# A change to a kernel

A Trainium2 kernel in raw Bass. Each change is traced through the code before it is run; then its result is given, and at the end why.

## The inputs

From the reference program:

~~~python
kernel_name = 'mk_adaln_attn_ffn_d1_seqx_r8_4dcc5e'
~~~

The reference program's inputs, by name, type and shape:

~~~text
x: float32 [2, 512, 128]
cond_1024: float32 [2, 128]
L0_cond_Wx: float32 [128, 512]
L0_cond_Wh: float32 [128, 512]
L0_cond_b: float32 [512]
L0_attn_W_qkv: float32 [128, 384]
L0_attn_b_qkv: float32 [384]
L0_attn_ln_w: float32 [128]
L0_attn_ln_b: float32 [128]
L0_cond2_W_z: float32 [128, 128]
L0_cond2_U_z: float32 [128, 128]
L0_cond2_C_z: float32 [128, 128]
L0_cond2_b_z: float32 [128]
L0_cond2_W_r: float32 [128, 128]
L0_cond2_U_r: float32 [128, 128]
L0_cond2_C_r: float32 [128, 128]
L0_cond2_b_r: float32 [128]
L0_cond2_W: float32 [128, 128]
L0_cond2_U: float32 [128, 128]
L0_cond2_C: float32 [128, 128]
L0_cond2_b: float32 [128]
L0_ffn_gate: float32 [128, 8]
L0_ffn_W1: float32 [8, 128, 256]
L0_ffn_b1: float32 [8, 256]
L0_ffn_W2: float32 [8, 256, 128]
L0_ffn_b2: float32 [8, 128]
~~~

## The kernel

This version passes the check below. Parts that the changes do not touch are left out, as marked.

~~~python
from contextlib import ExitStack
import concourse.bass as bass
from concourse import mybir
F32 = mybir.dt.float32
BF16 = mybir.dt.bfloat16
FP16 = mybir.dt.float16
ALU = mybir.AluOpType
ACT = mybir.ActivationFunctionType
AX = mybir.AxisListType
D = 128
SPAN = 32
LN_EPS = 1e-5
NE, HID = 8, 256
EULER = 2.718281828459045
HSCALE = 4096.0
GRID = 1.5 * 2.0 ** 24
PARTS_W, PARTS_H = 3, 2
PROD_FIRST = [(2, 0), (1, 0), (0, 0)]
PROD_SECOND = [(1, 1), (0, 1)]
PROD_X = [(2, 0), (1, 1), (0, 2), (1, 0), (0, 1), (0, 0)]
def adaln_kernel(nc: bass.Bass, t_in, out: bass.AP):
    B, T, _ = t_in["x"].shape
    C = SPAN
    NCH = T // C
    SEG = 2 * C
    NSEG = T // SEG
    LAG = 12
    FIRST = C + LAG
    R = C * B
    TOK = T * B
    NT = TOK // 128
    TILE = 128 // B
    KH = HID // 128
    HALF = 512
    assert TILE == SEG and KH == 2
    LH = 0
    GH = LH + 4 * D
    QKV = GH + 3 * D
    NSTATE = QKV + 3 * D
    LX = NSTATE
    GX = LX + 4 * D
    NW = GX + 3 * D
    SCORE_SCALE = 1.0 / float(D * SPAN) ** 0.5
    with ExitStack() as ctx:
        def sb(name, shape, dt=F32):
            return ctx.enter_context(nc.sbuf_tensor(name, shape, dt))
        def pb(name, shape=(128, 512)):
            return ctx.enter_context(nc.psum_tensor(name, list(shape), F32))
        def sem(name):
            return ctx.enter_context(nc.semaphore(name))
        wall = sb("wall", [128, NW])
        wrest = sb("wrest", [128, NW])
        wparts = sb("wparts", [128, PARTS_W, NW], BF16)
        cw = sb("cw", [128, 3 * D])
        condT = sb("condT", [128, B])
        xrows = sb("xrows", [R, NCH, D])
        xrest = sb("xrest", [128, TOK])
        xTparts = sb("xTparts", [128, 3, TOK + R], BF16)
        xchunk = sb("xchunk", [128, 3, R], BF16)
        ident = sb("ident", [128, 128])
        lnw = sb("lnw", [R, D])
        lnb = sb("lnb", [R, D])
        bqk = sb("bqk", [128, 2])
        bv = sb("bv", [2 * R, D])
        bias_in = sb("bias_in", [B, 7 * D])
        bias_sum = sb("bias_sum", [B, 7 * D])
        bias_rest = sb("bias_rest", [B, 7 * D])
        bias_p = sb("bias_p", [B, 7 * D], BF16)
        bias_rows = sb("bias_rows", [128, 7 * D], BF16)
        onehot = sb("onehot", [128, C, B], BF16)
        batch_rows = sb("batch_rows", [B, C * 2, B])
        mask = sb("mask", [128, R])
        neghalf = sb("neghalf", [R, 1])
        lstm_h = [sb(f"lstm_h{p}", [128, SEG + 1, B, 3], FP16) for p in range(PARTS_H)]
        l_gates = sb("l_gates", [128, 3, B, 3])
        l_g = sb("l_g", [128, B, 3])
# ... lines 77 to 82 left out
        wneg = sb("wneg", [128, 2, 2 * D], BF16)
# ... lines 84 to 126 left out
        p_a = pb("p_a")
# ... lines 128 to 131 left out
        def lstm_pre(c, g):
            return g_pre[c] if g == 3 else ifo_pre[c][:, :, g, :]
        zc_pre = [p[:, 0:2 * R].rearrange("p (t g b) -> p t g b", g=2, b=B) for p in p_zc]
        xT_bank = [p_a, p_b]
        p_vz, p_same = p_rg[1], p_zc[1]
        def expert_banks(last):
            return (p_lstm[0], p_lstm[1]) if last else (p_a, p_b)
        tail_banks = p_lstm + p_rg
        tail_out_banks = p_zc
        lstm_w_in = sem("lstm_w_in")
        rest_w_in = sem("rest_w_in")
        cond_in = sem("cond_in")
        small_in = sem("small_in")
        SMALL = 8
        x_in = sem("x_in")
        ffn_in = sem("ffn_in")
        x2_saved = sem("x2_saved")
        stored = sem("stored")
        pool_step = sem("pool_step")
        dve_step = sem("dve_step")
        ident_ready = sem("ident_ready")
        batch_rows_ready = sem("batch_rows_ready")
        consts_ready = sem("consts_ready")
        same_pre = sem("same_pre")
        mask_same = sem("mask_same")
        mask_ready = sem("mask_ready")
        xT_pre = sem("xT_pre")
        xT_ready = sem("xT_ready")
        vz_pre = sem("vz_pre")
        first_pre = sem("first_pre")
        bias_ready = sem("bias_ready")
        lstm_w_ready = sem("lstm_w_ready")
        rest_w_ready = sem("rest_w_ready")
        seg_sems = []
        def seg_sem(name):
            seg_sems.append(sem(name))
            return seg_sems[-1]
        lstm_h1_ready = seg_sem("lstm_h1_ready")
        lstm_h2_ready = seg_sem("lstm_h2_ready")
# ... lines 171 to 231 left out
        tail_gT_pre = sem("tail_gT_pre")
        tail_gT_ready = sem("tail_gT_ready")
        tail_hid_pre = sem("tail_hid_pre")
        tail_hid_ready = sem("tail_hid_ready")
        tail_eo_pre = sem("tail_eo_pre")
        tail_acc_ready = sem("tail_acc_ready")
        block = ctx.enter_context(nc.Block())
        def w(part, col):
            return wparts[:, part, col:col + D]
        def seg_end(eng, n):
            eng.drain().then_inc(seg_done, 1)
            eng.wait_ge(seg_go, n + 1)
            eng.sem_inc(seg_entered, 1)
        def lstm_place(i):
            return i // C, i % C
        def gru_place(i):
            t = i - C - LAG + SEG
            return t // C % 2, t % C
        def before(i):
            return i if i else SEG
        def attentions(first, last):
            return [(C, 0)] if first else [(0, -1)] if last else [(0, -1), (C, 0)]
        def gru_steps(first, last):
            return range(FIRST, SEG) if first else range(C + LAG) if last else range(SEG)
        def expert_work(first, last):
            if first:
                return {}
            work = [("gates", 0, 0), ("bias", 0, 0)]
            for e in range(NE):
                work += [("hidden", e, j) for j in range(KH)] + [("out", e, j) for j in range(KH)]
            if last:
                steps = range(1, C + LAG)
            else:
                steps = list(range(LAG, C)) + [C + LAG] + list(range(C + LAG + 2, SEG))
            return dict(zip(steps, work))
        LOGITS = C + LAG + 1
        GATE_STEPS = {i: j for j, i in enumerate([LOGITS + 1, LOGITS + 2, LOGITS + 3] + list(range(LOGITS + 5, LOGITS + 16)))}
        @block.sync
        def _(sp):
            def load(dst, src, s):
                sp.dma_start(dst, src).then_inc(s, 16)
            load(wall[:, LX:LX + 4 * D], t_in["L0_cond_Wx"], lstm_w_in)
            load(wall[:, LH:LH + 4 * D], t_in["L0_cond_Wh"], lstm_w_in)
            load(wall[:, QKV:QKV + 3 * D], t_in["L0_attn_W_qkv"], rest_w_in)
            for g, n in enumerate(("L0_cond2_U_r", "L0_cond2_U_z", "L0_cond2_U")):
                load(wall[:, GH + g * D:GH + (g + 1) * D], t_in[n], rest_w_in)
            for g, n in enumerate(("L0_cond2_W_r", "L0_cond2_W_z", "L0_cond2_W")):
                load(wall[:, GX + g * D:GX + (g + 1) * D], t_in[n], rest_w_in)
            load(gate_w[:, :], t_in["L0_ffn_gate"], ffn_in)
            load(w1[:, :, :], t_in["L0_ffn_W1"].rearrange("e d h -> d e h"), ffn_in)
            load(w2[:, :, :, :], t_in["L0_ffn_W2"].rearrange("e (k p) d -> p e k d", p=128), ffn_in)
            sp.dma_start(b1[:, :, :], t_in["L0_ffn_b1"].rearrange("e (k p) -> p e k", p=128),
                         allow_slow_non_contiguous=True).then_inc(ffn_in, 16)
            load(b2[:, :], t_in["L0_ffn_b2"], ffn_in)
            def end_segment(n):
                sp.wait_ge(seg_done, 4 * (n + 1))
                sp.sem_inc(seg_clearing, 1)
                sp.sem_clear(range(seg_sems[0].num, seg_sems[-1].num + 1))
                sp.drain().then_inc(seg_go, 1)
            def save_x2(n, first, last):
                for k, (_, c) in enumerate(attentions(first, last)):
                    sp.wait_ge(x2_ready, k + 1)
                    half = c % 2 * R
                    sp.dma_start(x2all[half:half + R, bass.ds(n + 1 + c, 1), :].rearrange("r n d -> r (n d)"),
                                 x2rows[:, :]).then_inc(x2_saved, 16)
            def slot(n):
                return x2all[:, bass.ds(n - 1, 1), :].rearrange("r n d -> r (n d)")
            save_x2(0, True, False)
            end_segment(0)
            with sp.Fori(1, NSEG) as n:
                sp.wait_ge(x2_saved, 16 * (2 * n - 1))
                sp.dma_start(acc[:, :], slot(n)).then_inc(acc_in, 16)
                save_x2(n, False, False)
                sp.wait_ge(acc_ready, NE + 1)
                sp.dma_start(slot(n), acc[:, :]).then_inc(acc_saved, 16)
                sp.wait_ge(acc_saved, 16)
                end_segment(n)
            save_x2(NSEG, False, True)
            def store(lo, hi):
                for b in range(B):
                    sp.dma_start(out[b, lo * TILE:hi * TILE, :].rearrange("(k t) d -> t k d", t=TILE),
                                 x2all[b:128:B, lo + 1:hi + 1, :]).then_inc(stored, 16)
            store(0, NT - 2)
            sp.wait_ge(acc_ready, NE + 1)
            store(NT - 2, NT - 1)
            sp.wait_ge(tail_acc_ready, NE + 1)
            store(NT - 1, NT)
            sp.wait_ge(stored, 16 * 3 * B)
        @block.gpsimd
        def _(pool):
# ... lines 322 to 342 left out
            pool.memset(xTparts[:, :, TOK:], 0.0)
            pool.memset(gathered[:, :, :], 0.0)
            pool.memset(x2all[:, 0, :], 0.0)
            pool.memset(gates[:, :], 0.0)
            pool.memset(euler[:, :], EULER)
            pool.memset(l_gates[:, :, :, :], 0.0)
            pool.memset(l_c[:, :, :], 0.0)
            pool.memset(l_g[:, :, :], 0.0)
            pool.memset(g_mul[:, :, :], 0.0)
            pool.memset(g_add[:, :, :], 0.0).then_inc(pool_step, 1)
            pool.wait_ge(pool_step, 7)
            pool.memset(lstm_h[0][:, :, :, 0], -HSCALE)
            pool.memset(g_rh1[:, :, 1], -1.0)
            pool.memset(g_mul[:, :, 4:6], 1.0)
            pool.memset(g_add[:, :, 4], GRID)
            pool.memset(g_add[:, :, 5], -GRID)
            pool.memset(g_add[:, :, 1], HSCALE).then_inc(consts_ready, 1)
            pool.wait_ge(consts_ready, 1)
            pool.wait_ge(mask_same, 1)
            pool.affine_select(out=mask[0:R, :], in_=mask[0:R, :], compare_op=ALU.is_gt, fill=0.0, base=0,
                               pattern=[[-1, R]], channel_multiplier=1).then_inc(mask_ready, 1)
            pool.affine_select(out=mask[R:2 * R, :], in_=mask[R:2 * R, :], compare_op=ALU.is_ge, fill=0.0, base=0,
                               pattern=[[1, R]], channel_multiplier=-1).then_inc(mask_ready, 1)
            def segment(n, first, last):
                atts = attentions(first, last)
                def residual(k):
                    if k:
                        pool.wait_ge(x2_ready, k)
                    pool.tensor_tensor(xln[:, :], xrows[:, bass.ds(2 * n + atts[k][1], 1), :].rearrange("r n d -> r (n d)"),
                                       lnb[:, :], ALU.add).then_inc(xln_ready, 1)
                    pool.wait_ge(xln_ready, k + 1)
                def next_inputs(k):
                    if k:
                        pool.wait_ge(lstm_in_used, k)
                    pool.tensor_copy(xchunk[:, :, :], xTparts[:, :, bass.ds((2 * n + 1 + k) * R, R)]).then_inc(xchunk_ready, 1)
                def inv_std(k):
                    pool.wait_ge(var_ready, k + 1)
                    pool.tensor_tensor(rstd[:, :], var_eps[:, :], neghalf[:, :], ALU.pow).then_inc(rstd_ready, 1)
                    pool.wait_ge(rstd_ready, k + 1)
                def gather(lo, hi, step):
                    pool.tensor_copy(gathered[:, step:step + hi - lo, :], gru_hf[:, lo + 1:hi + 1, :, 3]).then_inc(gathering, 1)
                if not first:
                    pool.tensor_copy(tile_h[:, :], gathered[:, :, :].rearrange("p t b -> p (t b)")).then_inc(tile_moved, 1)
                    pool.wait_ge(tile_moved, 1)
                    gather(FIRST, SEG, 0)
                if not last:
                    next_inputs(0)
                residual(0)
                if first:
                    next_inputs(1)
                inv_std(0)
                if not first and not last:
                    next_inputs(1)
                if not first:
                    pool.wait_ge(gru_hf_ready, C)
                    gather(0, C, SEG - FIRST)
                    if not last:
                        residual(1)
                        inv_std(1)
                    pool.wait_ge(gru_hf_ready, C + LAG)
                    gather(C, C + LAG, SEG - LAG)
                if not first and not last:
                    pool.wait_ge(gate_step, 3)
                    pool.tensor_tensor(exps[:, :], euler[:, :], expo[:, :], ALU.pow).then_inc(exps_ready, 1)
                if not last:
                    seg_end(pool, n)
            pool.wait_ge(x_in, 16 * B)
            pool.wait_ge(small_in, 16 * SMALL)
            pool.wait_ge(xT_ready, 1)
            pool.wait_ge(mask_ready, 2)
            pool.wait_ge(first_pre, 1)
            segment(0, True, False)
            with pool.Fori(1, NSEG) as n:
                segment(n, False, False)
            segment(NSEG, False, True)
            pool.wait_ge(tail_gate_step, 3)
            pool.tensor_tensor(exps[:, :], euler[:, :], expo[:, :], ALU.pow).then_inc(tail_exps_ready, 1)
        @block.scalar
        def _(act):
            for b in range(B):
                act.dma_start(xrows[b:R:B, :, :], t_in["x"][b].rearrange("(n t) d -> t n d", t=C)).then_inc(x_in, 16)
            act.dma_start(condT[:, :], t_in["cond_1024"].rearrange("b d -> d b"),
                          allow_slow_non_contiguous=True).then_inc(cond_in, 16)
            for g, n in enumerate(("L0_cond2_C_r", "L0_cond2_C_z", "L0_cond2_C")):
                act.dma_start(cw[:, g * D:(g + 1) * D], t_in[n]).then_inc(cond_in, 16)
            n_small = 0
            def small(dst, src):
                act.dma_start(dst, src).then_inc(small_in, 16)
                return 1
            n_small += small(bias_in[:, 0:4 * D], t_in["L0_cond_b"].partition_broadcast(B))
            for g, n in enumerate(("L0_cond2_b_r", "L0_cond2_b_z", "L0_cond2_b")):
                n_small += small(bias_in[:, (4 + g) * D:(5 + g) * D], t_in[n].partition_broadcast(B))
            n_small += small(lnw[:, :], t_in["L0_attn_ln_w"].partition_broadcast(R))
            n_small += small(lnb[:, :], t_in["L0_attn_ln_b"].partition_broadcast(R))
            act.dma_start(bqk[:, :], t_in["L0_attn_b_qkv"][0:2 * D].rearrange("(k p) -> p k", p=128),
                          allow_slow_non_contiguous=True).then_inc(small_in, 16)
            n_small += 1
            n_small += small(bv[R:2 * R, :], t_in["L0_attn_b_qkv"][2 * D:3 * D].partition_broadcast(R))
            assert n_small == SMALL
            def query(k):
                act.wait_ge(q_pre_ready, k)
                act.activation(qT[:, :], p_a[:, 0:R], ACT.Identity, bias=bqk[:, 0:1]).then_inc(q_ready, 1)
            def move_keys(k):
                act.wait_ge(s_pre_ready, k)
                act.activation(kT[:, 0:R], kT[:, R:2 * R], ACT.Copy).then_inc(keys_moved, 1)
            def move_values(k):
                act.wait_ge(o_ready, k)
                act.activation(vrows[0:R, :], vrows[R:2 * R, :], ACT.Copy).then_inc(values_moved, 1)
            side = {1: query, 4: move_keys, 5: move_values}
            def relu(e, j, last):
                act.wait_ge(hid_pre, KH * e + j + 1)
                act.activation(hidden[:, j, :], expert_banks(last)[0][:, 0:128], ACT.Relu, bias=b1[:, e, j:j + 1],
                               scale=1.0 / HSCALE).then_inc(hid_ready, 1)
            def segment(n, first, last):
                steps = gru_steps(first, last)
                starts = [a for a, _ in attentions(first, last)]
                work = expert_work(first, last)
                for i in range(C + LAG if last else SEG):
                    for k, a in enumerate(starts):
                        if i - a in side:
                            side[i - a](k + 1)
                    what, e, j = work.get(i - 1, ("", 0, 0))
                    if what == "hidden":
                        relu(e, j, last)
                    if i in steps:
                        s = i - steps[0] + 1
                        c, t = gru_place(i)
                        act.wait_ge(gru_r_pre_ready, s)
                        act.activation(gru_hf[:, before(i), :, 2], r_pre[c][:, t, :], ACT.Sigmoid).then_inc(gru_r_ready, 1)
                        act.wait_ge(gru_z_pre_ready, s)
                        act.activation(g_zc[:, :], zc_pre[c][:, t, 0, :], ACT.Sigmoid, scale=-1.0).then_inc(gru_zc_ready, 1)
                        act.activation(g_mul[:, :, 2], zc_pre[c][:, t, 0, :], ACT.Sigmoid).then_inc(gru_z_ready, 1)
                    if not last:
                        c, t = lstm_place(i)
                        j = 3 * B * t
                        act.wait_ge(lstm_ifo_pre_ready, i + 1)
                        act.activation(l_gates[:, :, :, 0].rearrange("p g b -> p (g b)"), p_lstm[c][:, j:j + 3 * B], ACT.Sigmoid).then_inc(lstm_sig_ready, 1)
                        act.wait_ge(lstm_g_pre_ready, i + 1)
                        act.activation(l_g[:, :, 1], g_pre[c][:, t, :], ACT.Tanh).then_inc(lstm_g_ready, 1)
                    if i in steps:
                        c, t = gru_place(i)
                        act.wait_ge(gru_c_pre_ready, s)
                        act.activation(g_mul[:, :, 3], zc_pre[c][:, t, 1, :], ACT.Tanh).then_inc(gru_t_ready, 1)
                    if not last:
                        act.wait_ge(lstm_c_ready, i + 1)
                        act.activation(l_gates[:, 2, :, 1], l_c[:, :, 1], ACT.Tanh).then_inc(lstm_tc_ready, 1)
                if not last:
                    seg_end(act, n)
            act.wait_ge(consts_ready, 1)
            act.wait_ge(small_in, 16 * SMALL)
            segment(0, True, False)
            act.wait_ge(ffn_in, 16 * 5)
            with act.Fori(1, NSEG) as n:
                segment(n, False, False)
            segment(NSEG, False, True)
            for i in range(KH * NE):
                act.wait_ge(tail_hid_pre, i + 1)
                act.activation(tail_hidden[:, i // KH, i % KH, :], tail_banks[i % 4][:, 0:128], ACT.Relu,
                               bias=b1[:, i // KH, i % KH:i % KH + 1], scale=1.0 / HSCALE).then_inc(tail_hid_ready, 1)
        @block.vector
        def _(dve):
            def link(ins, n=[0]):
                n[0] += 1
                ins.then_inc(dve_step, 1)
                dve.wait_ge(dve_step, n[0])
            def split3(parts, src, rest, scale=None):
                if scale is None:
                    link(dve.tensor_copy(parts[0], src))
                    link(dve.tensor_tensor(rest, src, parts[0], ALU.subtract))
                else:
                    link(dve.tensor_scalar(parts[0], src, scale, None, ALU.mult))
                    link(dve.scalar_tensor_tensor(out=rest, in0=src, scalar=scale, in1=parts[0],
                                                  op0=ALU.mult, op1=ALU.subtract))
                link(dve.tensor_copy(parts[1], rest))
                return dve.tensor_tensor(parts[2], rest, parts[1], ALU.subtract)
            def split_w(lo, hi, scale=None):
                return split3([wparts[:, p, lo:hi] for p in range(3)], wall[:, lo:hi], wrest[:, lo:hi], scale)
            link(dve.memset(bias_rows[:, :], 0.0))
            link(dve.memset(top[:, :], -1.0))
            dve.wait_ge(lstm_w_in, 32)
            split_w(LX, LX + 4 * D).then_inc(lstm_w_ready, 1)
            for h in range(TOK // HALF):
                dve.wait_ge(xT_pre, (h + 1) * (HALF // R))
                ins = split3([xTparts[:, p, h * HALF:(h + 1) * HALF] for p in range(3)], xT_bank[h][:, :],
                             xrest[:, h * HALF:(h + 1) * HALF])
                link(ins)
            link(dve.tensor_copy(xchunk[:, :, :], xTparts[:, :, 0:R]))
            dve.sem_inc(xT_ready, 1)
            split_w(LH, LH + 4 * D, 1.0 / HSCALE).then_inc(lstm_w_ready, 1)
            dve.wait_ge(small_in, 16 * SMALL)
            dve.wait_ge(vz_pre, 1)
            link(dve.tensor_copy(bias_sum[:, 0:4 * D], bias_in[:, 0:4 * D]))
            link(dve.tensor_tensor(bias_sum[:, 4 * D:7 * D], p_vz[0:B, 0:3 * D], bias_in[:, 4 * D:7 * D], ALU.add))
            link(dve.tensor_copy(bias_p[:, :], bias_sum[:, :]))
            link(dve.tensor_copy(bias_rows[0:B, :], bias_p[:, :]))
            link(dve.tensor_tensor(bias_rest[:, :], bias_sum[:, :], bias_p[:, :], ALU.subtract))
            link(dve.tensor_copy(bias_p[:, :], bias_rest[:, :]))
            link(dve.tensor_copy(bias_rows[32:32 + B, :], bias_p[:, :]))
            dve.tensor_tensor(bias_rows[64:64 + B, :], bias_rest[:, :], bias_p[:, :], ALU.subtract).then_inc(bias_ready, 1)
            dve.wait_ge(same_pre, 1)
            dve.tensor_scalar(mask[:, :], p_same[:, 0:R], SCORE_SCALE, None, ALU.mult).then_inc(mask_same, 1)
            dve.wait_ge(rest_w_in, 16 * 7)
            link(split_w(GH, NSTATE, 1.0 / HSCALE))
            dve.tensor_scalar(wneg[:, :, :], wparts[:, 0:2, GH:GH + 2 * D], -1.0, None, ALU.mult)
            split_w(GX, NW).then_inc(rest_w_ready, 1)
            dve.wait_ge(consts_ready, 1)
            dve.wait_ge(mask_ready, 2)
            def scan(out_, mul, op, other):
                def flat(x):
                    return x.rearrange("p b k -> p (b k)")
                return dve.tensor_tensor_scan(flat(out_), flat(mul), flat(other), 0.0, ALU.mult, op)
            def gru_gates(i, s):
                was = gru_hf[:, before(i), :, :]
                dve.wait_ge(gru_r_ready, s)
                dve.tensor_tensor(g_rh1[:, :, 3], was[:, :, 2], was[:, :, 3], ALU.mult).then_inc(gru_rh1_ready, 1)
                dve.wait_ge(gru_rh1_ready, s)
                scan(g_rh2[:, :, :], was, ALU.subtract, g_rh1[:, :, :]).then_inc(gru_rh2_ready, 1)
                dve.wait_ge(gru_zc_ready, s)
                dve.tensor_tensor(g_add[:, :, 3], g_zc[:, :], was[:, :, 3], ALU.mult).then_inc(gru_kept_ready, 1)
            def gru_state(i, s, kept, last):
                if kept and i == FIRST:
# ... lines 564 to 566 left out
                if last:
                    dve.wait_ge(gru_kept_ready, s)
                scan(now, g_mul[:, :, :], ALU.add, g_add[:, :, :]).then_inc(gru_hf_ready, 1)
                scan(gru_h1[:, :, :], g_mul[:, :, :], ALU.add, g_add[:, :, :]).then_inc(gru_h1_ready, 1)
                dve.wait_ge(gru_hf_ready, s)
                dve.scalar_tensor_tensor(out=gru_h2[:, :], in0=now[:, :, 4], scalar=GRID, in1=now[:, :, 3],
                                         op0=ALU.subtract, op1=ALU.subtract).then_inc(gru_h2_ready, 1)
            def lstm_cell(i):
                dve.wait_ge(lstm_sig_ready, i + 1)
                dve.tensor_tensor(l_gates[:, 0, :, 1], l_gates[:, 1, :, 0], l_c[:, :, 1], ALU.mult).then_inc(lstm_fc_ready, 1)
                dve.wait_ge(lstm_fc_ready, i + 1)
                dve.wait_ge(lstm_g_ready, i + 1)
                scan(l_c[:, :, :], l_g[:, :, :], ALU.add, l_gates[:, 0, :, :]).then_inc(lstm_c_ready, 1)
            l_out = l_gates[:, :, :, :].rearrange("p g b k -> p (g b k)")[:, 2 * 3 * B - 1:3 * 3 * B - 1]
            def lstm_state(i):
                dve.wait_ge(lstm_tc_ready, i + 1)
                dve.scalar_tensor_tensor(out=lstm_h[0][:, i + 1, :, 2], in0=l_gates[:, 2, :, 0], scalar=HSCALE,
                                         in1=l_gates[:, 2, :, 1], op0=ALU.mult, op1=ALU.mult).then_inc(lstm_h1_ready, 1)
                dve.wait_ge(lstm_h1_ready, i + 1)
                dve.tensor_tensor_scan(lstm_h[1][:, i + 1, :, :].rearrange("p b k -> p (b k)"), l_out,
                                       lstm_h[0][:, i + 1, :, :].rearrange("p b k -> p (b k)"), 0.0,
                                       ALU.mult, ALU.subtract).then_inc(lstm_h2_ready, 1)
            def keys(k, saved):
                if k > 1:
                    dve.wait_ge(keys_moved, k - 1)
                dve.wait_ge(k_pre_ready, k)
                dve.tensor_scalar(kT[:, R:2 * R], p_b[:, 0:R], bqk[:, 1:2], None, ALU.add).then_inc(k_ready, 1)
            def values(k, saved):
                if k > 1:
                    dve.wait_ge(values_moved, k - 1)
                dve.wait_ge(v_pre_ready, k)
                dve.tensor_tensor(vrows[R:2 * R, :], p_a[R:2 * R, 0:D], bv[R:2 * R, :], ALU.add).then_inc(v_ready, 1)
            def masked_scores(k, saved):
                dve.wait_ge(s_pre_ready, k)
                dve.tensor_tensor(sT[:, :], p_b[:, 0:R], mask[:, :], ALU.mult).then_inc(s_ready, 1)
            def ln_stats(k, saved):
                dve.wait_ge(o_ready, k)
                dve.bn_stats(stats[:, :], p_b[0:R, 0:D]).then_inc(ln_step, 1)
            def ln_variance(k, saved):
                dve.wait_ge(ln_step, 3 * k - 2)
                dve.bn_aggr(aggr[:, :], stats[:, :]).then_inc(ln_step, 1)
# ... lines 608 to 620 left out
            def split_a(k, saved):
                dve.wait_ge(x2T_ready, k)
                dve.tensor_copy(x2parts[0][:, :], p_a[:, 0:R]).then_inc(x2p_ready, 1)
            def split_b(k, saved):
                dve.wait_ge(x2p_ready, 3 * k - 2)
                dve.tensor_tensor(x2rest[:, :], p_a[:, 0:R], x2parts[0][:, :], ALU.subtract).then_inc(x2_split, 1)
            def split_c(k, saved):
                dve.wait_ge(x2_split, k)
                dve.tensor_copy(x2parts[1][:, :], x2rest[:, :]).then_inc(x2p_ready, 1)
            def split_d(k, saved):
                dve.wait_ge(x2p_ready, 3 * k - 1)
                dve.tensor_tensor(x2parts[2][:, :], x2rest[:, :], x2parts[1][:, :], ALU.subtract).then_inc(x2p_ready, 1)
# ... lines 633 to 662 left out
            def expert_sums(what, e, j, last):
# ... lines 664 to 668 left out
                elif what == "bias":
                    dve.wait_ge(eo_pre, 1)
                    if last:
                        dve.wait_ge(x2_saved, 16 * (NCH - 1))
                    else:
                        dve.wait_ge(acc_in, 16)
                    dve.tensor_tensor(total, bank_e[:, 0:D], total, ALU.add).then_inc(acc_ready, 1)
                elif what == "out" and j == KH - 1:
                    dve.wait_ge(eo_pre, e + 2)
                    dve.wait_ge(acc_ready, e + 1)
                    dve.scalar_tensor_tensor(out=total, in0=bank_e[:, 0:D], scalar=gates[:, e:e + 1], in1=total,
                                             op0=ALU.mult, op1=ALU.add).then_inc(acc_ready, 1)
            def segment(n, first, last):
                steps = gru_steps(first, last)
                atts = attentions(first, last)
                kept = not first
                work = expert_work(first, last)
                for i in range(C + LAG if last else SEG):
                    for k, (a, c) in enumerate(atts):
                        for piece in side.get(i - a, []):
                            piece(k + 1, None if first else 16 * (2 * n + c))
                    if i - 1 in work:
                        expert_sums(*work[i - 1], last)
                    if not first and not last and i in GATE_STEPS:
                        next_gates(GATE_STEPS[i])
                    if i in steps:
                        gru_gates(i, i - steps[0] + 1)
                    if not last:
                        lstm_cell(i)
                    if i in steps:
                        gru_state(i, i - steps[0] + 1, kept, last)
                    if not last:
                        lstm_state(i)
                if not last:
                    seg_end(dve, n)
# ... lines 704 to 715 left out
            dve.tensor_copy(gates_T[:, :], p_a[0:NE, 0:128]).then_inc(tail_gT_ready, 1)
            dve.wait_ge(x2_saved, 16 * NCH)
            dve.wait_ge(tail_eo_pre, 1)
            last_tile = x2all[:, NT, :]
            dve.tensor_tensor(last_tile, p_b[:, 0:D], last_tile, ALU.add).then_inc(tail_acc_ready, 1)
            for e in range(NE):
                dve.wait_ge(tail_eo_pre, e + 2)
                dve.wait_ge(tail_acc_ready, e + 1)
                dve.scalar_tensor_tensor(out=last_tile, in0=tail_out_banks[e % 2][:, 0:D], scalar=gates[:, e:e + 1],
                                         in1=last_tile, op0=ALU.mult, op1=ALU.add).then_inc(tail_acc_ready, 1)
        @block.tensor
        def _(pe):
            def mm(out_, lhsT, rhs, start=False):
                return pe.matmul(out_, lhsT, rhs, start=start, stop=True, skip_group_check=True)
            def by_step(x):
                return x.rearrange("p (t b) -> p t b", b=B)
            def lstm_from_x(c, g):
                mm(lstm_pre(c, g), bias_rows[:, g * D:(g + 1) * D], onehot[:, :, :], start=(g in (3, 0)))
                for a, b in PROD_X:
                    ins = mm(lstm_pre(c, g), w(a, LX + g * D), by_step(xchunk[:, b, :]))
                return ins
            def gru_outs(c):
                return [r_pre[c], zc_pre[c][:, :, 0, :], zc_pre[c][:, :, 1, :]]
            pe.wait_ge(ident_ready, 1)
            pe.wait_ge(x_in, 16 * B)
            for n in range(NCH):
                h, j = n * R // HALF, n * R % HALF
                pe.transpose(xT_bank[h][:, j:j + R], xrows[:, n, :], ident[0:R, 0:R]).then_inc(xT_pre, 1)
            pe.wait_ge(cond_in, 16 * 4)
            mm(p_vz[0:B, 0:3 * D], condT[:, :], cw[:, :], start=True).then_inc(vz_pre, 1)
            pe.wait_ge(batch_rows_ready, 1)
            batches = batch_rows[:, :, :].rearrange("p t b -> p (t b)")
            mm(p_same[:, 0:R], batches, batches[:, 0:R], start=True).then_inc(same_pre, 1)
            pe.wait_ge(bias_ready, 1)
            pe.wait_ge(consts_ready, 1)
            pe.wait_ge(lstm_w_ready, 2)
            pe.wait_ge(xT_ready, 1)
            for g in (3, 0, 1, 2):
                lstm_from_x(0, g)
            for g in range(4):
                ins = mm(lstm_pre(0, g)[:, 0, :], wall[:, LH + g * D:LH + (g + 1) * D], condT[:, :])
            ins.then_inc(first_pre, 1)
            pe.wait_ge(rest_w_ready, 1)
            def lstm_products(i, gates, pairs):
                c, t = lstm_place(i)
                for g in gates:
                    for a, b in pairs:
                        ins = mm(lstm_pre(c, g)[:, t, :], w(a, LH + g * D), lstm_h[b][:, before(i), :, 2])
                return ins
# ... lines 765 to 772 left out
            def states(c):
                lo = 1 if c == 0 else 1 + C
                return [lstm_h[p][:, lo:lo + C, :, 2].rearrange("p t b -> p (t b)") for p in range(PARTS_H)]
            def queries_keys(k, c, last):
                if k == 2:
                    pe.wait_ge(hid_ready, sum(1 for i, x in expert_work(False, False).items() if i < C and x[0] == "hidden"))
                    pe.wait_ge(acc_ready, 1 + sum(1 for i, x in expert_work(False, False).items()
                                                  if i < C and x[0] == "out" and x[2] == KH - 1))
                for j, (out_, done) in enumerate(((p_a, q_pre_ready), (p_b, k_pre_ready))):
                    for m, (a, b) in enumerate(pairs):
                        ins = mm(out_[:, 0:R], w(a, QKV + j * D), states(c)[b], start=(m == 0))
                    ins.then_inc(done, 1)
            def values(k, c, last):
                pe.wait_ge(q_ready, k)
                for m, (a, b) in enumerate(pairs):
                    ins = mm(p_a[R:2 * R, 0:D], states(c)[b], w(a, QKV + 2 * D), start=(m == 0))
                ins.then_inc(v_pre_ready, 1)
            def scores(k, c, last):
                pe.wait_ge(k_ready, k)
                mm(p_b[:, 0:R], kT[:, :], qT[:, :], start=True).then_inc(s_pre_ready, 1)
            def output(k, c, last):
                pe.wait_ge(s_ready, k)
                pe.wait_ge(v_ready, k)
                mm(p_b[0:R, 0:D], sT[:, :], vrows[:, :], start=True).then_inc(o_ready, 1)
            def columns(k, c, last):
                pe.wait_ge(x2_ready, k)
                pe.transpose(p_a[:, 0:R], x2rows[:, :], ident[0:R, 0:R]).then_inc(x2T_ready, 1)
            def gru_from_x(part):
                def piece(k, c, last):
                    outs = gru_outs(c % 2)
                    if part == 0:
                        for g in range(3):
                            mm(outs[g], bias_rows[:, (4 + g) * D:(5 + g) * D], onehot[:, :, :],
                               start=(g == 1 or g == 0 and last))
                    pe.wait_ge(x2p_ready, 3 * (k - 1) + part + 1)
                    for g in range(3):
                        for a in range(3 - part):
                            mm(outs[g], w(a, GX + g * D), by_step(x2parts[part][:, :]))
# ... lines 811 to 813 left out
            AHEAD = {4: 3, 5: 0, 6: 1, 11: 2}
            def experts(what, e, j, last, logits_before):
# ... lines 816 to 818 left out
                elif what == "bias":
                    pe.wait_ge(gT_ready, 1)
                    mm(bank_e[:, 0:D], gates_T[:, :], b2[:, :], start=True).then_inc(eo_pre, 1)
                elif what == "hidden":
                    if e or j:
# ... lines 824 to 826 left out
                    if logits_before:
                        pe.wait_ge(gate_step, 1)
                    mm(bank_h[:, 0:128], w1[:, e, j * 128:(j + 1) * 128], tile_h[:, :], start=True).then_inc(hid_pre, 1)
                elif what == "out":
                    if j == 0:
# ... lines 832 to 834 left out
                    if j == KH - 1:
                        ins.then_inc(eo_pre, 1)
            def segment(n, first, last):
                steps = gru_steps(first, last)
                atts = attentions(first, last)
                work = expert_work(first, last)
                for i in range(C + LAG if last else SEG):
                    s = i - steps[0]
                    if i in steps:
                        if s:
                            pe.wait_ge(gru_h1_ready, s)
                        gru_products(i, 0, PROD_FIRST)
                        if s:
                            pe.wait_ge(gru_h2_ready, s)
                        gru_products(i, 0, PROD_SECOND).then_inc(gru_r_pre_ready, 1)
                        gru_products(i, 1, PROD_FIRST + PROD_SECOND).then_inc(gru_z_pre_ready, 1)
                    if not last:
                        if i:
                            pe.wait_ge(lstm_h1_ready, i)
                        lstm_products(i, range(3), PROD_FIRST)
                        if i:
                            pe.wait_ge(lstm_h2_ready, i)
                        lstm_products(i, range(3), PROD_SECOND).then_inc(lstm_ifo_pre_ready, 1)
                        if i in steps:
                            pe.wait_ge(gru_r_ready, s + 1)
                        lstm_products(i, [3], PROD_FIRST + PROD_SECOND).then_inc(lstm_g_pre_ready, 1)
                    if i in steps:
                        pe.wait_ge(gru_rh1_ready, s + 1)
                        pe.wait_ge(gru_z_ready, s + 1)
                        gru_products(i, 2, PROD_FIRST)
                    if i in steps:
                        pe.wait_ge(gru_rh2_ready, s + 1)
                        gru_products(i, 2, PROD_SECOND).then_inc(gru_c_pre_ready, 1)
                    for k, (a, c) in enumerate(atts):
                        if i - a in side:
                            side[i - a](k + 1, c, last)
                    if i in work:
                        experts(*work[i], last, not last and i > LOGITS)
                    if not first and not last and i == LOGITS:
                        pe.wait_ge(gathering, 3)
                        mm(p_a[:, 0:NE], gathered[:, :, :].rearrange("p t b -> p (t b)"), gate_w[:, :],
                           start=True).then_inc(logits_ready, 1)
                    if not last and i % C in AHEAD:
                        k, g = i // C + 1, AHEAD[i % C]
                        pe.wait_ge(xchunk_ready, k)
                        ins = lstm_from_x(k % 2, g)
                        if g == 2:
                            ins.then_inc(lstm_in_used, 1)
                if not last:
                    seg_end(pe, n)
# ... lines 885 to 910 left out
_INS = ["x", "cond_1024", "L0_cond_Wx", "L0_cond_Wh", "L0_cond_b", "L0_attn_W_qkv", "L0_attn_b_qkv",
# ... lines 912 to 914 left out
def kernel(**inputs):
# ... lines 916 to 920 left out
    arrays, t_in = {}, {}
    for name in _INS:
        a = _np.ascontiguousarray(inputs[name])
        arrays[f"in_{name}"] = a
        t_in[name] = nc.dram_tensor(f"in_{name}", a.shape, _mybir.dt.from_np(a.dtype), kind="ExternalInput").ap()
    out = nc.dram_tensor("out_0", inputs["x"].shape, _mybir.dt.float32, kind="ExternalOutput").ap()
# ... lines 927 to 930 left out
~~~

## The check

Each version is built for the chip and then run in the instruction-level simulator with its race detector on. The run must end, and the outputs must be finite and agree with the reference within bounds. A version can fail by a data race, a semaphore race, a deadlock, NaN or inf, wrong values, a read of memory that it has not written, or a refusal by the build. The simulator fills memory that was never written with NaN and refuses most reads of bytes that still belong to an earlier tile. The race detector takes semaphore waits and drains, with what follows from them, as order. Queue order serves between TensorE's matmuls and transposes, except in the row-tile case below; on another engine it does not order a compute instruction's write after an earlier compute instruction's read, whatever the distance. It also counts as data races, when nothing orders them, two engines on one PSUM bank and 32-partition quadrant, reads included; two matmuls from different row tiles of one tiling mode into one bank and quadrant; and two Pool instructions in which different Q7 cores both read or both write the same 16 partitions, the cores being counted from each operand's start partition. A wait on an engine's compute instruction covers its earlier compute instructions. Most reads of SBUF or PSUM bytes last written under another tensor's name are refused, padding included.

## Change 1, to the kernel above

~~~diff
--- before.py
+++ after.py
@@ -62,11 +62,13 @@
         lnb = sb("lnb", [R, D])
         bqk = sb("bqk", [128, 2])
         bv = sb("bv", [2 * R, D])
-        bias_in = sb("bias_in", [B, 7 * D])
-        bias_sum = sb("bias_sum", [B, 7 * D])
-        bias_rest = sb("bias_rest", [B, 7 * D])
-        bias_p = sb("bias_p", [B, 7 * D], BF16)
+        GROUPS = 3 * 32
+        condT3 = sb("condT3", [128, 3, 32])
+        bias_in = sb("bias_in", [GROUPS, 7 * D])
+        bias_sum = sb("bias_sum", [GROUPS, 3 * D])
+        bias_rest = sb("bias_rest", [GROUPS, 7 * D])
         bias_rows = sb("bias_rows", [128, 7 * D], BF16)
+        warm = sb("warm", [1, 1])
         onehot = sb("onehot", [128, C, B], BF16)
         batch_rows = sb("batch_rows", [B, C * 2, B])
         mask = sb("mask", [128, R])
@@ -138,11 +140,13 @@
             return (p_lstm[0], p_lstm[1]) if last else (p_a, p_b)
         tail_banks = p_lstm + p_rg
         tail_out_banks = p_zc
-        lstm_w_in = sem("lstm_w_in")
+        lstm_wx_in = sem("lstm_wx_in")
+        lstm_wh_in = sem("lstm_wh_in")
         rest_w_in = sem("rest_w_in")
         cond_in = sem("cond_in")
         small_in = sem("small_in")
-        SMALL = 8
+        lstm_b_in = sem("lstm_b_in")
+        SMALL = 7
         x_in = sem("x_in")
         ffn_in = sem("ffn_in")
         x2_saved = sem("x2_saved")
@@ -156,12 +160,15 @@
         mask_same = sem("mask_same")
         mask_ready = sem("mask_ready")
         xT_pre = sem("xT_pre")
-        xT_ready = sem("xT_ready")
+        vz_ready = sem("vz_ready")
+        setup_step = sem("setup_step")
         vz_pre = sem("vz_pre")
         first_pre = sem("first_pre")
-        bias_ready = sem("bias_ready")
+        cond3_ready = sem("cond3_ready")
+        bias_rows_zero = sem("bias_rows_zero")
+        bias_step = sem("bias_step")
+        xchunk_first = sem("xchunk_first")
         lstm_w_ready = sem("lstm_w_ready")
-        rest_w_ready = sem("rest_w_ready")
         seg_sems = []
         def seg_sem(name):
             seg_sems.append(sem(name))
@@ -235,6 +242,7 @@
         tail_hid_ready = sem("tail_hid_ready")
         tail_eo_pre = sem("tail_eo_pre")
         tail_acc_ready = sem("tail_acc_ready")
+        SETUP_LATER = 2 * 4 + 3 * 4 + 1
         block = ctx.enter_context(nc.Block())
         def w(part, col):
             return wparts[:, part, col:col + D]
@@ -270,13 +278,14 @@
         def _(sp):
             def load(dst, src, s):
                 sp.dma_start(dst, src).then_inc(s, 16)
-            load(wall[:, LX:LX + 4 * D], t_in["L0_cond_Wx"], lstm_w_in)
-            load(wall[:, LH:LH + 4 * D], t_in["L0_cond_Wh"], lstm_w_in)
+            load(wall[:, LX:LX + 4 * D], t_in["L0_cond_Wx"], lstm_wx_in)
+            load(wall[:, LH:LH + 4 * D], t_in["L0_cond_Wh"], lstm_wh_in)
             load(wall[:, QKV:QKV + 3 * D], t_in["L0_attn_W_qkv"], rest_w_in)
             for g, n in enumerate(("L0_cond2_U_r", "L0_cond2_U_z", "L0_cond2_U")):
                 load(wall[:, GH + g * D:GH + (g + 1) * D], t_in[n], rest_w_in)
             for g, n in enumerate(("L0_cond2_W_r", "L0_cond2_W_z", "L0_cond2_W")):
                 load(wall[:, GX + g * D:GX + (g + 1) * D], t_in[n], rest_w_in)
+            sp.wait_ge(small_in, 16 * SMALL)
             load(gate_w[:, :], t_in["L0_ffn_gate"], ffn_in)
             load(w1[:, :, :], t_in["L0_ffn_W1"].rearrange("e d h -> d e h"), ffn_in)
             load(w2[:, :, :, :], t_in["L0_ffn_W2"].rearrange("e (k p) d -> p e k d", p=128), ffn_in)
@@ -346,6 +355,7 @@
             pool.memset(gates[:, :], 0.0)
             pool.memset(euler[:, :], EULER)
             pool.memset(l_gates[:, :, :, :], 0.0)
+            pool.memset(condT3[:, :, :], 0.0)
             pool.memset(l_c[:, :, :], 0.0)
             pool.memset(l_g[:, :, :], 0.0)
             pool.memset(g_mul[:, :, :], 0.0)
@@ -358,6 +368,20 @@
             pool.memset(g_add[:, :, 5], -GRID)
             pool.memset(g_add[:, :, 1], HSCALE).then_inc(consts_ready, 1)
             pool.wait_ge(consts_ready, 1)
+            def bias_parts(src, lo, hi, done):
+                rows, rest = bias_rows[0:GROUPS, lo:hi], bias_rest[:, lo:hi]
+                pool.tensor_copy(rows, src).then_inc(bias_step, 1)
+                pool.wait_ge(bias_step, done + 1)
+                pool.tensor_tensor(rest, src, rows, ALU.subtract).then_inc(bias_step, 1)
+                pool.wait_ge(bias_step, done + 2)
+                pool.tensor_copy(bias_rows[0:64, lo:hi], rest[0:64]).then_inc(bias_step, 1)
+                pool.wait_ge(bias_step, done + 3)
+                pool.tensor_tensor(bias_rows[0:32, lo:hi], rest[0:32], bias_rows[0:32, lo:hi],
+                                   ALU.subtract).then_inc(bias_step, 1)
+                pool.wait_ge(bias_step, done + 4)
+            pool.wait_ge(bias_rows_zero, 1)
+            pool.wait_ge(lstm_b_in, 16)
+            bias_parts(bias_in[:, 0:4 * D], 0, 4 * D, 0)
             pool.wait_ge(mask_same, 1)
             pool.affine_select(out=mask[0:R, :], in_=mask[0:R, :], compare_op=ALU.is_gt, fill=0.0, base=0,
                                pattern=[[-1, R]], channel_multiplier=1).then_inc(mask_ready, 1)
@@ -407,9 +431,11 @@
                 if not last:
                     seg_end(pool, n)
             pool.wait_ge(x_in, 16 * B)
+            pool.wait_ge(mask_ready, 2)
             pool.wait_ge(small_in, 16 * SMALL)
-            pool.wait_ge(xT_ready, 1)
-            pool.wait_ge(mask_ready, 2)
+            pool.wait_ge(vz_ready, 1)
+            bias_parts(bias_sum[:, :], 4 * D, 7 * D, 4)
+            pool.wait_ge(setup_step, 4)
             pool.wait_ge(first_pre, 1)
             segment(0, True, False)
             with pool.Fori(1, NSEG) as n:
@@ -421,6 +447,7 @@
         def _(act):
             for b in range(B):
                 act.dma_start(xrows[b:R:B, :, :], t_in["x"][b].rearrange("(n t) d -> t n d", t=C)).then_inc(x_in, 16)
+            act.dma_start(bias_in[:, 0:4 * D], t_in["L0_cond_b"].partition_broadcast(GROUPS)).then_inc(lstm_b_in, 16)
             act.dma_start(condT[:, :], t_in["cond_1024"].rearrange("b d -> d b"),
                           allow_slow_non_contiguous=True).then_inc(cond_in, 16)
             for g, n in enumerate(("L0_cond2_C_r", "L0_cond2_C_z", "L0_cond2_C")):
@@ -429,9 +456,8 @@
             def small(dst, src):
                 act.dma_start(dst, src).then_inc(small_in, 16)
                 return 1
-            n_small += small(bias_in[:, 0:4 * D], t_in["L0_cond_b"].partition_broadcast(B))
             for g, n in enumerate(("L0_cond2_b_r", "L0_cond2_b_z", "L0_cond2_b")):
-                n_small += small(bias_in[:, (4 + g) * D:(5 + g) * D], t_in[n].partition_broadcast(B))
+                n_small += small(bias_in[:, (4 + g) * D:(5 + g) * D], t_in[n].partition_broadcast(GROUPS))
             n_small += small(lnw[:, :], t_in["L0_attn_ln_w"].partition_broadcast(R))
             n_small += small(lnb[:, :], t_in["L0_attn_ln_b"].partition_broadcast(R))
             act.dma_start(bqk[:, :], t_in["L0_attn_b_qkv"][0:2 * D].rearrange("(k p) -> p k", p=128),
@@ -458,6 +484,8 @@
                 starts = [a for a, _ in attentions(first, last)]
                 work = expert_work(first, last)
                 for i in range(C + LAG if last else SEG):
+                    if first and i == C:
+                        act.wait_ge(small_in, 16 * SMALL)
                     for k, a in enumerate(starts):
                         if i - a in side:
                             side[i - a](k + 1)
@@ -489,7 +517,11 @@
                 if not last:
                     seg_end(act, n)
             act.wait_ge(consts_ready, 1)
-            act.wait_ge(small_in, 16 * SMALL)
+            act.activation(warm[:, :], neghalf[0:1, :], ACT.Sigmoid)
+            act.wait_ge(cond_in, 16 * 4)
+            for q in range(3):
+                ins = act.activation(condT3[:, q, 0:B], condT[:, :], ACT.Copy)
+            ins.then_inc(cond3_ready, 1)
             segment(0, True, False)
             act.wait_ge(ffn_in, 16 * 5)
             with act.Fori(1, NSEG) as n:
@@ -517,36 +549,44 @@
                 return dve.tensor_tensor(parts[2], rest, parts[1], ALU.subtract)
             def split_w(lo, hi, scale=None):
                 return split3([wparts[:, p, lo:hi] for p in range(3)], wall[:, lo:hi], wrest[:, lo:hi], scale)
-            link(dve.memset(bias_rows[:, :], 0.0))
+            dve.memset(bias_rows[:, :], 0.0).then_inc(bias_rows_zero, 1)
             link(dve.memset(top[:, :], -1.0))
-            dve.wait_ge(lstm_w_in, 32)
+            dve.wait_ge(lstm_wx_in, 16)
             split_w(LX, LX + 4 * D).then_inc(lstm_w_ready, 1)
-            for h in range(TOK // HALF):
-                dve.wait_ge(xT_pre, (h + 1) * (HALF // R))
-                ins = split3([xTparts[:, p, h * HALF:(h + 1) * HALF] for p in range(3)], xT_bank[h][:, :],
-                             xrest[:, h * HALF:(h + 1) * HALF])
-                link(ins)
-            link(dve.tensor_copy(xchunk[:, :, :], xTparts[:, :, 0:R]))
-            dve.sem_inc(xT_ready, 1)
+            dve.wait_ge(xT_pre, HALF // R)
+            xp = [xchunk[:, p, :] for p in range(3)]
+            split3(xp, xT_bank[0][:, 0:R], xrest[:, 0:R]).then_inc(xchunk_first, 1)
+            dve.wait_ge(lstm_wh_in, 16)
             split_w(LH, LH + 4 * D, 1.0 / HSCALE).then_inc(lstm_w_ready, 1)
-            dve.wait_ge(small_in, 16 * SMALL)
-            dve.wait_ge(vz_pre, 1)
-            link(dve.tensor_copy(bias_sum[:, 0:4 * D], bias_in[:, 0:4 * D]))
-            link(dve.tensor_tensor(bias_sum[:, 4 * D:7 * D], p_vz[0:B, 0:3 * D], bias_in[:, 4 * D:7 * D], ALU.add))
-            link(dve.tensor_copy(bias_p[:, :], bias_sum[:, :]))
-            link(dve.tensor_copy(bias_rows[0:B, :], bias_p[:, :]))
-            link(dve.tensor_tensor(bias_rest[:, :], bias_sum[:, :], bias_p[:, :], ALU.subtract))
-            link(dve.tensor_copy(bias_p[:, :], bias_rest[:, :]))
-            link(dve.tensor_copy(bias_rows[32:32 + B, :], bias_p[:, :]))
-            dve.tensor_tensor(bias_rows[64:64 + B, :], bias_rest[:, :], bias_p[:, :], ALU.subtract).then_inc(bias_ready, 1)
             dve.wait_ge(same_pre, 1)
             dve.tensor_scalar(mask[:, :], p_same[:, 0:R], SCORE_SCALE, None, ALU.mult).then_inc(mask_same, 1)
-            dve.wait_ge(rest_w_in, 16 * 7)
-            link(split_w(GH, NSTATE, 1.0 / HSCALE))
-            dve.tensor_scalar(wneg[:, :, :], wparts[:, 0:2, GH:GH + 2 * D], -1.0, None, ALU.mult)
-            split_w(GX, NW).then_inc(rest_w_ready, 1)
+            dve.wait_ge(vz_pre, 1)
+            dve.wait_ge(small_in, 16 * SMALL)
+            dve.tensor_tensor(bias_sum[:, :], p_vz[0:GROUPS, 0:3 * D], bias_in[:, 4 * D:7 * D], ALU.add).then_inc(vz_ready, 1)
             dve.wait_ge(consts_ready, 1)
-            dve.wait_ge(mask_ready, 2)
+            def split_later(parts, src, rest, scale=1.0):
+                return [lambda: dve.tensor_scalar(parts[0], src, scale, None, ALU.mult),
+                        lambda: dve.scalar_tensor_tensor(out=rest, in0=src, scalar=scale, in1=parts[0],
+                                                         op0=ALU.mult, op1=ALU.subtract),
+                        lambda: dve.tensor_copy(parts[1], rest),
+                        lambda: dve.tensor_tensor(parts[2], rest, parts[1], ALU.subtract)]
+            later = []
+            for h in range(TOK // HALF):
+                later += split_later([xTparts[:, p, h * HALF:(h + 1) * HALF] for p in range(3)], xT_bank[h][:, :],
+                                     xrest[:, h * HALF:(h + 1) * HALF])
+            for lo, scale in ((QKV, 1.0 / HSCALE), (GH, 1.0 / HSCALE), (GX, 1.0)):
+                later += split_later([wparts[:, p, lo:lo + 3 * D] for p in range(3)], wall[:, lo:lo + 3 * D],
+                                     wrest[:, lo:lo + 3 * D], scale)
+            later += [lambda: dve.tensor_scalar(wneg[:, :, :], wparts[:, 0:2, GH:GH + 2 * D], -1.0, None, ALU.mult)]
+            assert len(later) == SETUP_LATER <= C
+            def setup_later(i):
+                if i == 0:
+                    dve.wait_ge(xT_pre, NCH)
+                elif i == 2 * 4:
+                    dve.wait_ge(rest_w_in, 16 * 7)
+                if i:
+                    dve.wait_ge(setup_step, i)
+                later[i]().then_inc(setup_step, 1)
             def scan(out_, mul, op, other):
                 def flat(x):
                     return x.rearrange("p b k -> p (b k)")
@@ -684,6 +724,10 @@
                 kept = not first
                 work = expert_work(first, last)
                 for i in range(C + LAG if last else SEG):
+                    if first and i < len(later):
+                        setup_later(i)
+                    if first and i == C:
+                        dve.wait_ge(mask_ready, 2)
                     for k, (a, c) in enumerate(atts):
                         for piece in side.get(i - a, []):
                             piece(k + 1, None if first else 16 * (2 * n + c))
@@ -741,21 +785,22 @@
             for n in range(NCH):
                 h, j = n * R // HALF, n * R % HALF
                 pe.transpose(xT_bank[h][:, j:j + R], xrows[:, n, :], ident[0:R, 0:R]).then_inc(xT_pre, 1)
-            pe.wait_ge(cond_in, 16 * 4)
-            mm(p_vz[0:B, 0:3 * D], condT[:, :], cw[:, :], start=True).then_inc(vz_pre, 1)
             pe.wait_ge(batch_rows_ready, 1)
             batches = batch_rows[:, :, :].rearrange("p t b -> p (t b)")
             mm(p_same[:, 0:R], batches, batches[:, 0:R], start=True).then_inc(same_pre, 1)
-            pe.wait_ge(bias_ready, 1)
+            pe.wait_ge(bias_step, 4)
             pe.wait_ge(consts_ready, 1)
-            pe.wait_ge(lstm_w_ready, 2)
-            pe.wait_ge(xT_ready, 1)
+            pe.wait_ge(xchunk_first, 1)
             for g in (3, 0, 1, 2):
                 lstm_from_x(0, g)
+            pe.wait_ge(cond_in, 16 * 4)
+            pe.wait_ge(lstm_wh_in, 16)
             for g in range(4):
                 ins = mm(lstm_pre(0, g)[:, 0, :], wall[:, LH + g * D:LH + (g + 1) * D], condT[:, :])
             ins.then_inc(first_pre, 1)
-            pe.wait_ge(rest_w_ready, 1)
+            pe.wait_ge(cond3_ready, 1)
+            mm(p_vz[0:GROUPS, 0:3 * D], condT3[:, :, :].rearrange("p q r -> p (q r)"), cw[:, :], start=True).then_inc(vz_pre, 1)
+            pe.wait_ge(lstm_w_ready, 2)
             def lstm_products(i, gates, pairs):
                 c, t = lstm_place(i)
                 for g in gates:
@@ -839,6 +884,9 @@
                 atts = attentions(first, last)
                 work = expert_work(first, last)
                 for i in range(C + LAG if last else SEG):
+                    if first and i == C:
+                        pe.wait_ge(setup_step, SETUP_LATER)
+                        pe.wait_ge(bias_step, 8)
                     s = i - steps[0]
                     if i in steps:
                         if s:
~~~

### Trace

**Step 1. The hunks in order.**
- Buffers: `condT3` [128,3,32] and `warm` [1,1] are new, `bias_in`/`bias_rest` grow to 96 rows, `bias_sum` shrinks to [96,3D], `bias_p` goes.
- Semaphores: `lstm_w_in` splits in two; `lstm_b_in`, `vz_ready`, `setup_step`, `cond3_ready`, `bias_rows_zero`, `bias_step` and `xchunk_first` appear; `xT_ready`, `bias_ready` and `rest_w_ready` go; SMALL is 7; SETUP_LATER is 25.
- SP: per-weight semaphores, and a wait on `small_in` before the FFN loads.
- Pool: memset of `condT3`; `bias_parts` called twice; waits before segment 0 changed.
- ACT: early `bias_in` DMA, `warm`, three copies into `condT3`; the `small_in` wait moves to i == C.
- DVE: shorter setup; 25 pieces run in segment 0; the `mask_ready` wait moves to i == C.
- PE: `p_vz` matmul moves after `first_pre` and has 96 output rows; waits on `setup_step` and `bias_step` at i == C.

**Step 2. Sizes.** `TILE == SEG` with C = 32 gives B = 2 and R = 64. Two `xT_bank` entries of 512 columns fit TOK = 1024, so T = 512, NCH = 16, NSEG = 8. `later` holds 2·4 + 3·4 + 1 = 25 entries, which satisfies `len(later) == SETUP_LATER <= C`. The small loads are three biases, `lnw`, `lnb`, `bqk` and `bv`, seven in all. `rest_w_in` still gets 1 + 3 + 3 = 7 DMAs. SBUF shrinks: `condT3` adds 384 bytes per partition, while `bias_sum` loses 2048 and `bias_p` 1792.

**Step 3. Is the bias still a correct three-part sum?** `bias_parts` puts the bf16 value p1 in rows 0–95, forms rest = src − p1, overwrites rows 0–63 with p2 = bf16(rest), then rows 0–31 with rest − p2. Rows 64–95 hold p1, 32–63 p2, 0–31 p3. Each step waits for `bias_step` of the one before, so the in-place last step reads settled p2. All operands start at partition 0, so each Q7 core keeps its own partitions. No operand is in PSUM, which the Trainium skill forbids to GpSimd.

For the GRU columns `condT3` column 32q+b holds cond b, so output rows 32q+b of `p_vz` have the condition term and other rows zero. Rows other than 32q+b now hold finite bias instead of zero. They contribute only if `onehot` is nonzero there; its fill lies in the left-out Pool lines. The name and the earlier rows 0, 32 and 64 agree with a nonzero entry only at 32q+b, and the verdict cannot rest on an unseen line.

**Step 4. Who writes the new bytes first?** The Pool memset of `condT3` precedes `g_add ... then_inc(consts_ready, 1)`; ACT waits `consts_ready` and `cond_in` 64 before its copies, and PE waits `cond3_ready`. All 96 columns are written. `bias_rows` is zeroed by DVE with `bias_rows_zero`; Pool waits on it, and PE waits `bias_step` 4, so rows 96–127 are ordered too. `bias_in` columns 0:4D arrive under `lstm_b_in`, the rest under `small_in`, which DVE awaits before `bias_sum`. `warm` reads `neghalf` after `consts_ready`; its fill is left out.

**Step 5. Did removing `lstm_w_ready` 2 before `lstm_from_x(0, g)` expose LX parts?** PE now waits `xchunk_first`. That increment is on a DVE instruction after `split_w(LX, ...)`, and a wait on it covers earlier DVE instructions. The fp32 products on `wall[:, LH...]` wait `lstm_wh_in` and `cond_in`. The LH parts are awaited by `lstm_w_ready` 2 before segment 0. Closed by those waits.

**Step 6. Does DVE overwrite `xrest[:, 0:R]` while its last setup read is open?** The first split reads `xrest` in the instruction that increments `xchunk_first`; piece 1 at i = 1 writes `xrest[:, 0:512]`. DVE queue order would not suffice. PE waits `xchunk_first`, later increments `vz_pre`, and DVE waits `vz_pre` before segment 0. The chain orders the write after the read.

**Step 7. The pieces inside segment 0.** At i = 0 DVE waits `xT_pre` 16; at i = 1 it waits `setup_step` 1, and so on to i = 24, where `wneg` reads GH parts from pieces 12–15. Piece 8 waits all seven weight DMAs. Rest ranges are disjoint between splits. PSUM sources `p_a` and `p_b` are read at pieces 0, 1, 4 and 5, one PSUM input each. PE's printed writes before i = 32 in this segment go to `p_lstm` and `p_rg`; its next uses of `p_a` and `p_b` follow `pe.wait_ge(setup_step, SETUP_LATER)` at i == C. GRU products start at 44 and attention at C, so QKV, GH, GX and `wneg` are behind that same wait. ACT's first query is at C + 1, after its `small_in` wait.

**Step 8. The moved `p_vz` in `p_rg[1]`.** Does its start flag clear a live group? `lstm_from_x(0, 3)` uses `g_pre[0]`, the c = 0 slot; the layout of `g_pre` is left out. On the reading that it lies in `p_rg[0]`, nothing live is in `p_rg[1]`. The next writer is `lstm_from_x(1, 3)` at i = 4, with start over the full bank. DVE's read of `p_vz` precedes its `lstm_h1_ready` increments, and PE has waited `lstm_h1_ready` 4 by then. So neither a bank conflict nor an early overwrite follows. `p_same` in `p_zc[1]` is not rewritten in segment 0: the first GRU place is `gru_place(44)` = (0, 0).

**Step 9. Can the engines wait in a circle?** PE needs `bias_step` 4, which needs only the DVE memset and a DMA. `xchunk_first` precedes DVE's wait on `vz_pre`. PE increments `same_pre` before waiting for the bias. ACT's `cond3_ready` needs `consts_ready` and DMAs. Pool then awaits `mask_same`, `vz_ready`, and `setup_step` 4. That count is reached at DVE step i = 3, which needs PE's steps 0–2; PE first needs Pool's `xchunk_ready` at i = 4. Pool's second `bias_parts` makes `bias_step` 8 before it enters segment 0, so PE's wait at C is met. No circle.

**Step 10. Does Pool's `next_inputs` read finished halves?** In segment 0 it copies chunks 1 and 2, columns 64–191, all in half 0, complete at `setup_step` 4. Its first write of `xchunk` follows `first_pre`, after PE's reads. Half 1 is first read at chunk 8, in segment 3, well past DVE's drain and `seg_done`. Chunk 16 is the memset tail.

**Step 11. Counts and clears.** Each DMA semaphore of the setup is awaited at its full total. `setup_step` and `bias_step` have one incrementing engine each and are declared before `seg_sems`, outside the cleared range. SP's added wait depends only on ACT's DMAs.

**Step 12. Weighing.** No step ended in a fault. The riskiest new access is the DVE read of `p_a`/`p_b` deep inside segment 0, closed by PE's wait on `setup_step` 25 at i == C; the remaining doubt is the unseen fill of `onehot`, which would show as wrong values. The forecast is that the version passes.

Verdict before the run: it passes the check (chance of passing: 82 in 100).

### Result

The version passed the check.

## Why change 1 passed

A near version failed with a data race:

~~~text
PsumBankConflict: PSUM bank conflict (core 0): DVE READ(p_a) and the earlier PE WRITE(p_a) both use PSUM bank 6, partitions 0-31, and nothing orders them: the earlier instruction is PE instruction #8 and engine DVE is only synchronized with PE instructions through #1.
Prior Instruction I-5096 :  PE Matmult out=[dt.float32@p_a_set+448:[[512, 128], [1, 64]]] in=[dt.float32@ident_set:[[128, 64], [1, 64]], dt.float32@xrows_set+896:[[2048, 64], [1, 128]]] start_tensor_calc=True stop_tensor_calc=True is_transpose=True tile_size=(64, 128) tile_position=(0, 0)  update:S[xT_pre]++1
[cut]
~~~

From that version to this one:

~~~diff
--- before.py
+++ after.py
@@ -554,5 +554,5 @@
             dve.wait_ge(lstm_wx_in, 16)
             split_w(LX, LX + 4 * D).then_inc(lstm_w_ready, 1)
-            dve.wait_ge(xT_pre, 1)
+            dve.wait_ge(xT_pre, HALF // R)
             xp = [xchunk[:, p, :] for p in range(3)]
             split3(xp, xT_bank[0][:, 0:R], xrest[:, 0:R]).then_inc(xchunk_first, 1)
~~~

The easiest place to break is DVE's early split of the first chunk. `split3(xp, xT_bank[0][:, 0:R], xrest[:, 0:R])` reads only 64 columns of `p_a`, which the first transpose alone fills. PE's next seven transposes, though, write the other columns of the same bank, up to the one at `p_a_set+448` (448/64 = chunk 7, the eighth).

The rule is in the check's text, the message and the PSUM page of the Trainium skill: two engines may not be on one bank and 32-partition quadrant unordered, even at disjoint columns.

`dve.wait_ge(xT_pre, HALF // R)` waits for 512/64 = 8 increments, one per transpose into `p_a`, so PE's writes to that bank are done. The second half goes to `p_b`. PE next writes `p_a` after `pe.wait_ge(setup_step, SETUP_LATER)`, which follows all of DVE's setup reads of it.

The near version had `dve.wait_ge(xT_pre, 1)`. Its data was ready, but the message says DVE was ordered with PE only through #1, and that nothing ordered its read after #8's write to bank 6, partitions 0-31. In the kernel before the change `dve.wait_ge(xT_pre, (h + 1) * (HALF // R))` gave the same cover. On a chip such an overlap is a `PSUM_COLLISION` with wrong read data, by the skill page; no chip was run.

The trace in hindsight. The forecast was right, but no step tested the early read of `xT_bank[0][:, 0:R]` against the later transposes. Step 6 took up that split only for `xrest`, and step 7 the bank reads in segment 0.

Step 2 is false: "25 entries"; 2·4 + 3·4 + 1 = 21. The same count is false in step 1 ("SETUP_LATER is 25", "25 pieces") and step 12 ("`setup_step` 25"); in step 7 "i = 24" should be 20. 21 still satisfies `<= C`, so the orders hold.

Step 3 left the `onehot` fill open and step 8 read the place of `g_pre` as a guess; step 4 left the fill of `neghalf` open. The pass shows only that no fault came of these in the simulator.

To carry over. When an early read takes a slice of a PSUM bank that another engine is still filling, check that the wait counts every write to that bank and quadrant that does not itself wait for the read, not only the write that produces the slice.
